# Adaptive-norm transformer block with norm-clipped attention and feed-forward layers

A Trainium2 kernel in raw Bass, and a series of changes to it. Each change is traced through the code, then its result is given.

The kernel treats two batch rows of 64 tokens as one tile of 128 partitions and runs T tiles through a software pipeline whose stages have lags L_A = 0 to L_G = 7. SP loads the modulation and gate rows and transposes the query and key rows, PE does the projections, scores and attention into PSUM, ACT does squares, exponentials and evacuations, DVE does scaling, softmax division and gating, and Pool does roots and small copies. Every engine walks the same slots, and in slot s a stage of lag L handles tile s - L. The engines are ordered by counting semaphores, most often one per event, with `after` skipping a wait whose count is zero or less. The gated attention output is kept in `g_all`, and a second phase over pairs of tiles does the feed-forward layers.

## The inputs

The reference program's inputs, by name, type and shape:

~~~text
x: float32 [128, 64, 256]
cond_1024: float32 [128, 256]
L0_cond_w_q: float32 [256, 256]
L0_cond_b_q: float32 [256]
L0_cond_w_k: float32 [256, 256]
L0_cond_b_k: float32 [256]
L0_cond_w_v: float32 [256, 256]
L0_cond_b_v: float32 [256]
L0_cond_w_o: float32 [256, 256]
L0_cond_b_o: float32 [256]
L0_cond_w_f1: float32 [256, 1024]
L0_cond_b_f1: float32 [1024]
L0_cond_w_f2: float32 [1024, 256]
L0_cond_b_f2: float32 [256]
L0_cond_w_ada: float32 [256, 1536]
L0_cond_b_ada: float32 [1536]
~~~

## The kernel

This version passes the check below. Parts that the changes do not touch are left out, as marked.

~~~python
import math
from contextlib import ExitStack
import numpy as np
import concourse.bass as bass
from concourse import mybir
F32 = mybir.dt.float32
BF16 = mybir.dt.bfloat16
F16 = mybir.dt.float16
ALU = mybir.AluOpType
ACT = mybir.ActivationFunctionType
AX = mybir.AxisListType
P = 128
EPS = 1e-7
EPS2 = 1e-14
LN_TINY = 1e-18
LN_EPS = 1e-6
MAX_ARG = float(np.float32(1.0 - 1e-5))
AM = 0.5 * math.log((1 + MAX_ARG) / (1 - MAX_ARG))
QK_UP = 64.0
SERIES_BELOW = 0.25
def _beta(a, b):
    return math.exp(math.lgamma(a) + math.lgamma(b) - math.lgamma(a + b))
def after(eng, sem, count):
    if isinstance(count, int) and count <= 0:
        return
    eng.wait_ge(sem, count)
def build(nc, x, cond, w_q, b_q, w_k, b_k, w_v, b_v, w_o, b_o, w_f1, b_f1, w_f2, b_f2, w_ada, b_ada, out):
    B, S, D = x.shape
    FF = w_f1.shape[1]
    H = 16
    HD = D // H
    C = D // P
    FC = FF // P
    TB = P // S
    T = B // TB
    HALF = T // 2
    RATIO = _beta(HD / 2, 0.5) / _beta(D / 2, 0.5)
    G = H // 2
    VW = HD + 1
    NF = 3 * H + 3
    SCALE = 1.0 / math.sqrt(HD)
    assert TB == 2 and C == 2 and H == 16 and HD == 16
    with ExitStack() as ctx:
        def sb(name, shape, dt=F32):
            return ctx.enter_context(nc.sbuf_tensor(name, shape, dt))
        def ps(name, shape):
            return ctx.enter_context(nc.psum_tensor(name, shape, F32))
        def sem(name):
            return ctx.enter_context(nc.semaphore(name))
        mod_dram = nc.dram_tensor("mod_rows", (B, 3 * D), F32).ap()
        mod2_dram = nc.dram_tensor("mod2_rows", (T // 2, TB, 2, 2 * D), F32).ap()
        gate2_dram = nc.dram_tensor("gate2_rows", (T // 2, TB, 2, D), F32).ap()
# ... lines 53 to 56 left out
        def scratch(n):
            at[0] += n
            return flat[:, at[0] - n:at[0]]
# ... lines 60 to 70 left out
        wqkv = sb("wqkv", [P, C, 3 * D])
        wo = sb("wo", [P, C, D])
        wff = sb("wff", [P, C, 2 * D])
        OUT_COLS = slice(P, P + D)
        NORM_COLS = slice(0, 4, 3)
        bqkv = sb("bqkv", [P, 3 * D])
        bo = sb("bo", [P, D])
        b2 = sb("b2", [P, D])
        ff_bias = sb("ff_bias", [P, 2 * D], BF16)
        ones16 = sb("ones16", [P, P], BF16)
        not_first = sb("not_first", [P, 2])
        bb = sb("bb", [P, 1])
        ident = sb("ident", [P, P])
# ... lines 84 to 128 left out
        xa = sb("xa", [P, 2, D])
        gates2 = (gate[:, :, :], bqkv[:, 0:2 * D].rearrange("p (j d) -> p j d", j=2))
        mod_b = sb("mod_b", [P, 2, 2 * D])
        mods2 = (mod[:, :, :], mod_b[:, :, :])
        qk4s = (qk4[:, :, :, :, :], mod_b[:, :, :].rearrange("p j n -> p (j n)").bitcast(F16).rearrange(
            "p (a h r d) -> p a h r d", a=2, h=H, r=4))
        lnx2 = (lnx, t)
        t2 = qkT[:, :, :, :].rearrange("p a g n -> p (a g n)").bitcast(F32).rearrange(
            "p (k j d) -> p k j d", k=2, j=2)
        t2T = qk4[:, :, :, :, :].rearrange("p a h r d -> p (a h r d)").bitcast(F32).rearrange(
            "p (k j c n) -> p k j c n", k=2, j=2, c=C)
        t2s = pT[:, :, :, :].rearrange("p e g n -> p (e g n)").rearrange("p (k j d) -> p k j d", k=2, j=2)
        bias_left = xa[:, :, :].rearrange("p j d -> p (j d)")
# ... lines 142 to 184 left out
        ln_taken = sem("ln_taken"); y0_ready = sem("y0_ready"); newton = sem("newton"); fac_ready = sem("fac_ready");
        qk_ready = sem("qk_ready"); high_ready = sem("high_ready"); low_ready = sem("low_ready"); again_ready = sem("again_ready"); v_ready = sem("v_ready")
        rows_begun = sem("rows_begun"); qkT_in = sem("qkT_in")
        s_psum = sem("s_psum"); p_ready = sem("p_ready")
        attend_begun = sem("attend_begun"); o_psum = sem("o_psum"); rden_ready = sem("rden_ready"); o_ready = sem("o_ready")
        oT_psum = sem("oT_psum"); oT_ready = sem("oT_ready")
        z_psum = sem("z_psum"); z_ready = sem("z_ready"); zg_ready = sem("zg_ready")
        xg_summed = sem("xg_summed"); z_squared = sem("z_squared"); zg_squared = sem("zg_squared")
        stats_kept = sem("stats_kept")
        factors_made = sem("factors_made"); alpha_made = sem("alpha_made"); sums_made = sem("sums_made")
        moment_step = sem("moment_step")
        mod2_in = [sem(f"mod2_in{k}") for k in range(2)]
        gate2_in = [sem(f"gate2_in{k}") for k in range(2)]
        bias_cleared = sem("bias_cleared"); bias_part = sem("bias_part")
        xa_ready = sem("xa_ready"); x1_ready = sem("x1_ready"); ln2_half = sem("ln2_half")
        t2_ready = sem("t2_ready"); t2_squared = sem("t2_squared"); rt2_ready = sem("rt2_ready"); ct2_ready = sem("ct2_ready")
        t2s_ready = sem("t2s_ready"); t2T_psum = sem("t2T_psum"); t2T_ready = sem("t2T_ready")
        ff_psum = sem("ff_psum"); qf_ready = sem("qf_ready"); hh_ready = sem("hh_ready"); rh_ready = sem("rh_ready"); ch_ready = sem("ch_ready")
        ff_ready = sem("ff_ready"); fg_ready = sem("fg_ready")
        ff_squared = sem("ff_squared"); fg_squared = sem("fg_squared"); xf_summed = sem("xf_summed")
# ... lines 205 to 210 left out
        def row(k):
            if k >= 26:
                return bn[:, :, :].rearrange("p t k -> p (t k)")[:, (k - 26) * T:(k - 25) * T]
            return arrays[:, k, :]
        x_t = x.rearrange("(t b) s d -> (b s) t d", b=TB)
        out_t = out.rearrange("(t b) s d -> (b s) t d", b=TB)
        def bcast(vec, n):
            return vec.rearrange("(a n) -> a n", a=1).broadcast_to([P, n])
        def mod_row(i, b, lo, hi):
            return mod_dram[bass.ds(TB * i + b, 1), lo:hi].broadcast_to([S, hi - lo])
        def pair_row(dram, i, b):
            row_ = dram[bass.ds(i, 1), b, :, :].rearrange("a j n -> a (j n)")
            return row_.broadcast_to([S, row_.shape[-1]])
        L_A, L_B, L_C, L_D, L_E, L_H, L_L, L_G = 0, 1, 2, 3, 4, 5, 6, 7
        FIRST = 8
        M_A, M_Q, M_B, M_N, M_P, M_D, M_O = 0, 1, 2, 6, 7, 8, 9
        TURN = 8
        GROUP = 4
        TAIL = 3
        FIN_STEPS = 15
        def run_slots(eng, slot, first, items, slots):
            for s in range(first):
                slot(s // 2, s % 2)
            with eng.Fori(first // 2, items // 2) as h:
                slot(h, 0)
                slot(h, 1)
            for s in range(items, slots):
                slot(s // 2, s % 2)
        def count(n):
            return min(n, T) if isinstance(n, int) else n
        def run_tiles(eng, slot):
            run_slots(eng, slot, FIRST, T, T + L_G)
        def run_pairs(eng, slot):
            for s in range(HALF + M_O):
                slot(s // TURN, s % TURN)
        def on(h, off, lag, items=T):
            return not isinstance(h, int) or 0 <= 2 * h + off - lag < items
        def at_start(h, off):
            return isinstance(h, int) and h == 0 and off == 0
        def on2(h, off, lag):
            return not isinstance(h, int) or 0 <= TURN * h + off - lag < HALF
        def on_sum(h, off, lag):
            return not isinstance(h, int) or 0 <= TURN * h + off - lag < HALF - TAIL
        def group_at(h, off, lag):
            if (off - lag) % GROUP or not on2(h, off, lag):
                return None
            return (TURN // GROUP) * h + (off - lag) // GROUP
        def parity(off, lag):
            return ((off - lag) % TURN) // GROUP
        block = ctx.enter_context(nc.Block())
        @block.sync
        def _(sp):
# ... lines 263 to 267 left out
                sp.dma_start(x_all[:, n * k:n * k + n, :], x_t[:, n * k:n * k + n, :]).then_inc(x_in[k], 16)
            for k, (w, b) in enumerate(((w_q, b_q), (w_k, b_k), (w_v, b_v))):
                sp.dma_start(wqkv[:, :, k * D:k * D + D], w.rearrange("(c p) n -> p c n", p=P)).then_inc(wqkv_in, 16)
                sp.dma_start(bqkv[:, k * D:k * D + D], bcast(b, D)).then_inc(wqkv_in, 16)
            for e in range(2):
                sp.dma_start(wo[:, e, :], w_o.rearrange("(g e d) n -> e g d n", e=2, d=HD)[e]).then_inc(rows_in, 16)
            sp.dma_start(bo[:, :], bcast(b_o, D)).then_inc(rows_in, 16)
            sp.dma_start(b2[:, :], bcast(b_f2, D)).then_inc(rows_in, 16)
            sp.wait_ge(mod_stored, 16)
            def slot(h, off):
                if on(h, off, L_A):
                    i, k = 2 * h + off, off % 2
                    after(sp, t_ready, i - 1)
                    for b in range(TB):
                        sp.dma_start(mod[S * b:S * b + S, k, :], mod_row(i, b, 0, 2 * D)).then_inc(mod_in[k], 16)
                if on(h, off, L_H):
                    i, k = 2 * h + off - L_H, (off - L_H) % 2
                    sp.wait_ge(again_ready, 2 * i + 2)
                    after(sp, s_psum, i)
                    sp.sem_inc(rows_begun, 1)
                    sp.dma_start(qkT[:, :, :, :].rearrange("p a g n -> p (a g) n"),
                                 qk4s[k].rearrange("p a h r d -> p (a h r d)"), transpose=True).then_inc(qkT_in, 16)
                if on(h, off, L_L):
                    i, k = 2 * h + off - L_L, (off - L_L) % 2
                    after(sp, zg_ready, i - 1)
                    for b in range(TB):
                        sp.dma_start(gate[S * b:S * b + S, k, :], mod_row(i, b, 2 * D, 3 * D)).then_inc(gate_in[k], 16)
            run_tiles(sp, slot)
            def slot2(h, off):
                if on2(h, off, M_A):
# ... lines 298 to 316 left out
            sp.wait_ge(t_ready, T)
            sp.wait_ge(zg_ready, T)
            sp.wait_ge(u_ready, T)
            sp.wait_ge(o_psum, T)
# ... lines 321 to 323 left out
        def _(pool):
            pool.memset(ident[:, :], 0.0).then_inc(ident_made, 1)
            pool.wait_ge(ident_made, 1)
            pool.affine_select(out=ident[:, :], in_=ident[:, :], compare_op=ALU.not_equal, fill=1.0,
# ... lines 328 to 333 left out
            pool.memset(c_lim[:, 2:3], 1.0)
            pool.memset(c_three[:, :], 3.0)
            pool.memset(c_mhalf[:, :], -0.5)
            pool.memset(c_tiny[:, :], LN_TINY).then_inc(consts_made, 1)
            pool.memset(ff_bias[:, :], 0.0).then_inc(bias_cleared, 1)
            pool.memset(ones16[:, :], 1.0).then_inc(bias_cleared, 1)
            pool.wait_ge(consts_made, 1)
            pool.memset(v[:, :, :, :], 1.0).then_inc(ones_set, 1)
            def token_root(i, k):
                pool.wait_ge(t_squared, i + 1)
                after(pool, ct_ready, i - 1)
                pool.tensor_tensor(rt[:, k:k + 1], ss_t[:, k:k + 1], c_mhalf[:, 0:1], ALU.pow).then_inc(rt_ready, 1)
            def head_roots(i):
# ... lines 347 to 352 left out
                pool.wait_ge(newton, 4 * i + 2)
                pool.tensor_tensor(nw[:, 2, :], nw[:, 1, :], c_three[:, :], ALU.subtract).then_inc(newton, 1)
                pool.wait_ge(newton, 4 * i + 3)
                pool.tensor_tensor(nw[:, 3, :], nw[:, 2, :], y0[:, :], ALU.mult).then_inc(newton, 1)
# ... lines 357 to 359 left out
            def scale_v(i, k):
# ... lines 361 to 363 left out
                pool.tensor_tensor(v[:, k, :, 0:HD], u[:, k, 2 * D:3 * D].rearrange("p (h d) -> p h d", d=HD),
                                   fac[:, 2 * H:3 * H].unsqueeze(2).broadcast_to([P, H, HD]), ALU.mult).then_inc(v_ready, 1)
            def low_parts(i, k):
                pool.wait_ge(high_ready, i + 1)
# ... lines 368 to 371 left out
                pool.tensor_tensor(low, qk[:, :].rearrange("p (a h d) -> p a h d", a=2, d=HD), big[:, :, :, 0, :],
                                   ALU.subtract).then_inc(low_ready, 1)
            def keep_stats(i, k):
                pool.wait_ge(z_squared, i + 1)
                pool.wait_ge(zg_squared, i + 1)
                pool.wait_ge(xg_summed, i + 1)
                pool.tensor_copy(stats[:, bass.ds(i, 1), :].rearrange("p a n -> p (a n)"), st[:, k, :]).then_inc(stats_kept, 1)
            def slot(h, off):
                if on(h, off, L_C):
                    token_root(2 * h + off - L_C, (off - L_C) % 2)
                if on(h, off, L_E):
                    low_parts(2 * h + off - L_E, (off - L_E) % 2)
                    scale_v(2 * h + off - L_E, (off - L_E) % 2)
                if on(h, off, L_D):
                    head_roots(2 * h + off - L_D)
                if on(h, off, L_G):
                    keep_stats(2 * h + off - L_G, (off - L_G) % 2)
            run_tiles(pool, slot)
            def token_roots2(i):
                pool.wait_ge(t2_squared, 2 * i + 2)
                after(pool, ct2_ready, i)
                pool.tensor_tensor(rt2[:, :], ss2[:, :], c_mhalf[:, 0:2], ALU.pow).then_inc(rt2_ready, 1)
            def inner_roots(i):
                pool.wait_ge(hh_ready, i + 1)
                after(pool, ch_ready, i)
                pool.tensor_tensor(rh[:, :], hh[:, :], c_mhalf[:, 0:2], ALU.pow).then_inc(rh_ready, 1)
            def output_roots(g, q):
                pool.wait_ge(ff_squared, 2 * GROUP * g + 2 * GROUP)
                after(pool, fin_step, FIN_STEPS * (g - 1) + 1)
                pool.tensor_tensor(rf[:, :], fst[:, q, 0, :], c_mhalf[:, :], ALU.pow).then_inc(rf_ready, 1)
            def norm_roots(g):
                pool.wait_ge(fin_step, FIN_STEPS * g + 4)
                pool.tensor_tensor(ina[:, :], fin[:, 3, :], c_mhalf[:, :], ALU.pow).then_inc(ina_ready, 1)
# ... lines 405 to 433 left out
        def _(act):
# ... lines 435 to 442 left out
            act.activation(ada[:, 0:4 * D], p_qkv[:, :], ACT.Copy).then_inc(ada_made, 1)
            act.activation(ada[:, 4 * D:6 * D], p_oz[:, :], ACT.Copy).then_inc(ada_made, 1)
            act.wait_ge(ada_made, 2)
            act.dma_start(mod_dram[:, :], ada[:, 0:3 * D]).then_inc(mod_stored, 16)
# ... lines 447 to 457 left out
            def elementwise(f, src, dst):
                asked[0] += 1
                act.wait_ge(vec_asks, asked[0])
                act.activation(row(dst), row(src), f).then_inc(act_answers, 1)
# ... lines 462 to 469 left out
            for m in range(C):
                act.activation(wff[:, m, OUT_COLS], p_s[:, m * 512:m * 512 + D], ACT.Copy).then_inc(ffw_made, 1)
                act.activation(wff[:, m, 3 * P * m:3 * P * m + P], s_bank[2 + m][:, m * P:m * P + P], ACT.Copy).then_inc(ffw_made, 1)
            act.activation(wff[:, 0, 3 * P:4 * P], s_bank[2][:, P:2 * P], ACT.Copy, scale=2.0).then_inc(ffw_made, 1)
            act.activation(bias_left[0:3, OUT_COLS], p_oz[0:3, 0:D], ACT.Copy).then_inc(ffw_made, 1)
            act.activation(bias_left[0:3, :].rearrange("p (b n) -> p b n", n=P)[:, NORM_COLS, :],
                           p_oz[0:3, D:2 * D].rearrange("p (b n) -> p b n", n=P), ACT.Copy, scale=2.0).then_inc(ffw_made, 1)
            def high_parts(i, k):
                act.wait_ge(qk_ready, 2 * i + 2)
                after(act, qkT_in, 16 * (i - 1))
                act.activation(qk4s[k][:, :, :, 0, :], qk[:, :].rearrange("p (a h d) -> p a h d", a=2, d=HD), ACT.Copy).then_inc(high_ready, 1)
            def evac_oT(i):
                act.wait_ge(oT_psum, i + 1)
                after(act, z_psum, i)
                act.activation(oT[:, :, :, :].rearrange("p e b s -> p b e s"), p_oz[:, 0:D].rearrange("p (b e s) -> p b e s", b=TB, e=2),
                               ACT.Copy).then_inc(oT_ready, 1)
            def evac_tT(i, k):
                act.wait_ge(tT_psum, i + 1)
                after(act, qkv_psum, i - 1)
                act.activation(tT[:, k, :, :].rearrange("p c n -> p (c n)"), p_t[:, 0:D], ACT.Copy).then_inc(tT_ready, 1)
            def square_u(i, k):
                act.wait_ge(u_ready, i + 1)
                after(act, heads_summed, i)
                act.activation(usq[:, :], u[:, k, :], ACT.Square).then_inc(u_squared, 1)
            def square_t(i, k):
                act.wait_ge(t_ready, i + 1)
                after(act, rt_ready, i - 1)
                after(act, t_squared, i)
                act.activation(junk[:, 0, :], t[:, :], ACT.Square, accum_out=ss_t[:, k:k + 1]).then_inc(t_squared, 1)
            def inverse_norms(i):
                act.wait_ge(rows_summed, i + 1)
                after(act, y0_ready, i)
                act.activation(lnh[:, :], hs[:, :], ACT.Ln, bias=c_tiny[:, 0:1]).then_inc(ln_taken, 1)
                act.wait_ge(ln_taken, i + 1)
                after(act, roots_ready, i)
                act.activation(y0[:, :], lnh[:, :], ACT.Exp, scale=-0.5).then_inc(y0_ready, 1)
            def square_z(i, k):
                act.wait_ge(z_ready, i + 1)
                after(act, stats_kept, i - 1)
                after(act, z_squared, i)
                act.activation(junk[:, 1, :], z[:, :], ACT.Square, accum_out=st[:, k, 0:1]).then_inc(z_squared, 1)
            def square_zg(i, k):
                act.wait_ge(zg_ready, i + 1)
                after(act, zg_squared, i)
                act.activation(junk[:, 2, :], g_all[:, bass.ds(i, 1), :].rearrange("p a d -> p (a d)"),
                               ACT.Square, accum_out=st[:, k, 3:4]).then_inc(zg_squared, 1)
            def exp_scores(i):
                act.wait_ge(s_psum, i + 1)
                after(act, o_psum, i)
                act.activation(pT[:, :, :, :].rearrange("p e g n -> p (e g n)"), p_s[:, :],
                               ACT.Exp, scale=SCALE / (QK_UP * QK_UP)).then_inc(p_ready, 1)
            def slot(h, off):
                if on(h, off, L_D):
                    square_u(2 * h + off - L_D, (off - L_D) % 2)
                if on(h, off, L_B):
                    evac_tT(2 * h + off - L_B, (off - L_B) % 2)
                if on(h, off, L_G):
                    square_z(2 * h + off - L_G, (off - L_G) % 2)
                if on(h, off, L_E):
                    high_parts(2 * h + off - L_E, (off - L_E) % 2)
                if on(h, off, L_A):
                    square_t(2 * h + off - L_A, (off - L_A) % 2)
                if on(h, off, L_D):
                    inverse_norms(2 * h + off - L_D)
                if on(h, off, L_L):
                    evac_oT(2 * h + off - L_L)
                if on(h, off, L_H):
                    exp_scores(2 * h + off - L_H)
                if on(h, off, L_G):
                    square_zg(2 * h + off - L_G, (off - L_G) % 2)
# ... lines 540 to 555 left out
            def square_t2(i, j, k):
# ... lines 557 to 559 left out
                after(act, t2_squared, n - 1)
                act.activation(junk2[:, 0, j, :], t2[:, k, j, :], ACT.Square, accum_out=ss2[:, j:j + 1]).then_inc(t2_squared, 1)
            def clip_rows(i, j, k):
                act.wait_ge(ct2_ready, i + 1)
# ... lines 564 to 566 left out
            def evac_t2T(i, k):
                act.wait_ge(t2T_psum, i + 1)
                after(act, ff_psum, 2 * (i - 1))
                act.activation(t2T[:, k, :, :, :].rearrange("p j c n -> p (j c n)"), p_t[:, :], ACT.Copy).then_inc(t2T_ready, 1)
            def square_ff(i, j, q, col):
                n = 2 * i + j
                act.wait_ge(ff_ready, n + 1)
                after(act, ff_squared, n - 1)
                act.activation(junk2[:, 1, j, :], ff[:, j, :], ACT.Square, accum_out=fst[:, q, 0, col + j:col + j + 1]).then_inc(ff_squared, 1)
            def square_fg(i, j, r, q, col):
                n = 2 * i + j
                act.wait_ge(fg_ready, n + 1)
                after(act, fg_squared, n - 1)
                act.activation(junk2[:, 2, j, :], fgs[r][:, j, :], ACT.Square, accum_out=fst[:, q, 1, col + j:col + j + 1]).then_inc(fg_squared, 1)
            def tanh_norm(g):
                act.wait_ge(fin_step, FIN_STEPS * g + 5)
                act.activation(th[:, :], fin[:, 4, :], ACT.Tanh).then_inc(th_ready, 1)
# ... lines 584 to 590 left out
            def evac_out(i, k):
                act.wait_ge(out_psum, i + 1)
                act.activation(x_all[:, bass.ds(2 * i, 2), :].rearrange("p a d -> p (a d)"), s_bank[2 + k][:, :], ACT.Copy).then_inc(out_ready, 1)
# ... lines 594 to 623 left out
        def _(pe):
# ... lines 625 to 628 left out
            pe.wait_ge(b1_in, 16)
            pe.transpose(p_t[:, D:D + FC], b1row, ident[0:FC, 0:FC]).then_inc(condT_psum, 1)
            pe.wait_ge(w1_in, 16)
            for k in range(FC // 2):
                after(pe, w1T_made, k - 1)
                for m in range(4):
                    fc, c = 2 * k + m // 2, m % 2
                    mm = pe.transpose(s_bank[2 + k % 2][:, m * P:m * P + P], w1[:, c, fc * P:fc * P + P], ident[:, :])
                mm.then_inc(w1T_psum, 1)
            pe.wait_ge(wada_in, 16)
            pe.wait_ge(scale_plus, 2)
# ... lines 640 to 642 left out
            for n, bank in enumerate((p_qkv[:, 0:512], p_qkv[:, 512:1024], p_oz[:, :])):
                for c in range(C):
                    pe.matmul(bank, condT[:, c, :], wada[:, c, n * 512:n * 512 + 512], start=c == 0, stop=False)
                mm = pe.matmul(bank, one_row, bada[:, n * 512:n * 512 + 512], start=False, stop=True)
            mm.then_inc(ada_psum, 1)
            pe.wait_ge(w1T_made, FC // 2)
            pe.wait_ge(w2_in, 16)
            pe.wait_ge(b1rep_made, 2)
            pe.wait_ge(ada_made, 2)
            def inner_sum(dst, lhs, rhs):
                for fc in range(FC):
                    mm = pe.matmul(dst, lhs(fc), rhs(fc), start=fc == 0, stop=fc == FC - 1)
                return mm
# ... lines 656 to 663 left out
            pe.wait_ge(wqkv_in, 96)
            pe.wait_ge(rows_in, 64)
            def transpose_t(i):
                pe.wait_ge(t_ready, i + 1)
                after(pe, tT_ready, i)
                for c in range(C):
                    mm = pe.transpose(p_t[:, c * P:c * P + P], t[:, c * P:c * P + P], ident[:, :])
                mm.then_inc(tT_psum, 1)
            def output_waits(i):
                pe.wait_ge(o_ready, i + 1)
                after(pe, z_ready, i)
            def transpose_o(i):
                for b in range(TB):
                    mm = pe.transpose(p_oz[:, b * P:b * P + P], o[:, b, :, :].rearrange("p g d -> p (g d)"), ident[:, :])
                mm.then_inc(oT_psum, 1)
            def project_o(i):
                pe.wait_ge(oT_ready, i + 1)
                for c in range(C):
                    mm = pe.matmul(p_oz[:, 0:D], oT[:, c, :, :].rearrange("p b s -> p (b s)"), wo[:, c, :], start=c == 0, stop=c == C - 1)
                mm.then_inc(z_psum, 1)
            def scores_wait(i):
                pe.wait_ge(qkT_in, 16 * i + 16)
                after(pe, p_ready, i)
            def scores(i):
                for g in range(G):
                    for e in range(2):
                        rows = slice(64 * e, 64 * e + 64)
                        for b in range(TB):
                            tok = slice(S * b, S * b + S)
                            col = 512 * e + S * g
                            mm = pe.matmul(p_s[tok, col:col + S], qkT[rows, 1, g, tok], qkT[rows, 0, g, tok], start=True, stop=True,
                                           skip_group_check=True)
                mm.then_inc(s_psum, 1)
            def qkv(i, k, a):
                if a == 0:
                    pe.wait_ge(tT_ready, i + 1)
                    after(pe, u_ready, i)
                for c in range(C):
                    mm = pe.matmul(p_qkv[:, a * D:a * D + D], tT[:, k, c, :], wqkv[:, c, a * D:a * D + D], start=c == 0, stop=c == C - 1)
                return mm
            def attend(i, k):
                pe.wait_ge(p_ready, i + 1)
                pe.wait_ge(v_ready, i + 1)
                after(pe, o_ready, i)
                pe.sem_inc(attend_begun, 1)
                for g in range(G):
                    for b in range(TB):
                        keys = slice(S * b, S * b + S)
                        for e in range(2):
                            col = 512 * b + g * VW
                            mm = pe.matmul(p_o[S * e:S * e + S, col:col + VW], pT[keys, e, g, :], v[keys, k, 2 * g + e, :],
                                           start=True, stop=True, skip_group_check=True)
                mm.then_inc(o_psum, 1)
            def slot(h, off):
                if isinstance(h, int) and 2 * h + off == 2:
                    pe.wait_ge(ffw_made, 8)
                if on(h, off, L_B):
                    transpose_t(2 * h + off - L_B)
                if on(h, off, L_C):
                    i, k = 2 * h + off - L_C, (off - L_C) % 2
                    qkv(i, k, 0)
                    qkv(i, k, 1)
                if on(h, off, L_L):
                    attend(2 * h + off - L_L, (off - L_L) % 2)
                if on(h, off, L_C):
                    qkv(i, k, 2).then_inc(qkv_psum, 1)
                if on(h, off, L_L):
                    output_waits(2 * h + off - L_L)
                if on(h, off, L_H):
                    scores_wait(2 * h + off - L_H)
                if on(h, off, L_L):
                    transpose_o(2 * h + off - L_L)
                if on(h, off, L_H):
                    scores(2 * h + off - L_H)
                if on(h, off, L_L):
                    project_o(2 * h + off - L_L)
            run_tiles(pe, slot)
            def transpose_t2(i, k):
                pe.wait_ge(t2s_ready, 2 * i + 2)
                after(pe, t2T_ready, i)
                for m in range(4):
                    mm = pe.transpose(p_t[:, m * P:m * P + P], t2s[:, k, m // 2, (m % 2) * P:(m % 2) * P + P], ident[:, :])
                mm.then_inc(t2T_psum, 1)
            def inner_start(i, k):
                after(pe, qf_ready, 2 * (i - 1))
                after(pe, ff_ready, 2 * (i - 1))
                for j in range(2):
                    pe.matmul((p_qkv, p_s)[k][:, 512 * j:512 * j + 512], ones16[:, :], ff_bias[:, :], start=True, stop=False)
            def inner(i, j, k):
                pe.wait_ge(t2T_ready, i + 1)
                for c in range(C):
                    mm = pe.matmul((p_qkv, p_s)[k][:, 512 * j + c * P:512 * j + 512], t2T[:, k, j, c, :], wff[:, c, c * P:2 * D],
                                   start=False, stop=c == C - 1)
                mm.then_inc(ff_psum, 1)
            def add_up(i, k, r):
                pe.wait_ge(diag_ready, 4 * i + 4)
                pe.wait_ge(fg_ready, 2 * i + 2)
                after(pe, out_ready, i - 1)
                for j in range(2):
# ... lines 763 to 766 left out
                    mm = pe.matmul(acc, diags[k][j][1], fgs[r][:, j, :], start=False, stop=True)
                mm.then_inc(out_psum, 1)
            def slot2(h, off):
                slots = TURN * h + off
# ... lines 771 to 782 left out
        def _(dve):
# ... lines 784 to 787 left out
            dve.wait_ge(b1rep_made, 1)
            dve.tensor_copy(b1rep, b1col.unsqueeze(2).broadcast_to([P, FC, P])).then_inc(b1rep_made, 1)
            dve.wait_ge(bada_in, 16)
            for n in (1, 4):
                dve.tensor_scalar(bada[:, n * D:n * D + D], bada[:, n * D:n * D + D], 1.0, None, ALU.add).then_inc(scale_plus, 1)
            n = T // 8
            for k in range(8):
# ... lines 795 to 800 left out
            def step(ins):
                ins.then_inc(vec_step, 1)
                steps[0] += 1
                dve.wait_ge(vec_step, steps[0])
            def tt(dst, a, b, f):
                step(dve.tensor_tensor(row(dst), row(a), row(b), f))
# ... lines 807 to 811 left out
            def stt(dst, a, s1, b, f1_, f2_):
                step(dve.scalar_tensor_tensor(out=row(dst), in0=row(a), scalar=s1, in1=row(b), op0=f1_, op1=f2_))
            def ask():
                dve.drain().then_inc(vec_asks, 1)
                asks[0] += 1
            def take():
                dve.wait_ge(act_answers, asks[0])
# ... lines 819 to 848 left out
            def scale_of_norm(dst):
                take_rsq(W4)
                tt(dst, W12, W4, ALU.mult)
            def tile_of(big, i):
                return big[:, bass.ds(i, 1), :].rearrange("p a d -> p (a d)")
            def modulate(i, k, half):
                dve.wait_ge(mod_in[k], 32 * half + 32)
                after(dve, t_ready, i)
                dve.scalar_tensor_tensor(out=lnx[:, :], in0=tile_of(x_all, i), scalar=arrays[:, MEAN, bass.ds(i, 1)],
                                         in1=mod[:, k, D:2 * D], op0=ALU.subtract, op1=ALU.mult).then_inc(ln_half, 1)
            dve.wait_ge(bn_done, T)
            part = lambda k: bn[:, :, k]
# ... lines 861 to 878 left out
            dve.wait_ge(wqkv_in, 96)
            dve.wait_ge(rows_in, 64)
            dve.wait_ge(ones_set, 1)
            dve.wait_ge(mod_stored, 16)
            dve.wait_ge(ada_stored, 64)
            def split_ff_bias():
                bias, left = ff_bias[0:3, :], bias_left[0:3, :]
                dve.wait_ge(ffw_made, 8)
                dve.tensor_scalar(not_first[:, 0:1], ident[:, 0:1], 1.0, None, ALU.subtract).then_inc(bias_part, 1)
                dve.wait_ge(bias_part, 1)
                dve.tensor_tensor(not_first[:, 1:2], not_first[:, 0:1], ident[:, 1:2], ALU.add).then_inc(bias_part, 1)
                dve.wait_ge(bias_cleared, 2)
                dve.wait_ge(bias_part, 2)
                for n in range(2):
                    dve.tensor_copy(bias, left).then_inc(bias_part, 1)
                    dve.wait_ge(bias_part, 2 * n + 3)
                    dve.scalar_tensor_tensor(out=left, in0=bias, scalar=not_first[0:3, n:n + 1], in1=left,
                                             op0=ALU.mult, op1=ALU.add).then_inc(bias_part, 1)
                    dve.wait_ge(bias_part, 2 * n + 4)
                dve.tensor_copy(bias, left).then_inc(ff_bias_made, 1)
            def shift_t(i, k):
                dve.wait_ge(ln_half, i + 1)
                after(dve, tT_psum, i)
                after(dve, t_squared, i)
                dve.scalar_tensor_tensor(out=t[:, :], in0=lnx[:, :], scalar=arrays[:, R1, bass.ds(i, 1)],
                                         in1=mod[:, k, 0:D], op0=ALU.mult, op1=ALU.add).then_inc(t_ready, 1)
            def clip_t(i, k):
                dve.wait_ge(rt_ready, i + 1)
                after(dve, u_ready, i - 1)
                dve.tensor_scalar(ct[:, k:k + 1], rt[:, k:k + 1], AM, 1.0, ALU.mult, ALU.min).then_inc(ct_ready, 1)
            def project(i, k):
                dve.wait_ge(qkv_psum, i + 1)
                dve.wait_ge(ct_ready, i + 1)
                after(dve, qk_ready, 2 * i - 2)
                after(dve, v_ready, i - 1)
                after(dve, u_squared, i - 1)
                dve.scalar_tensor_tensor(out=u[:, k, :], in0=p_qkv[:, 0:3 * D], scalar=ct[:, k:k + 1],
                                         in1=bqkv[:, :], op0=ALU.mult, op1=ALU.add).then_inc(u_ready, 1)
            def sum_squares(i):
                dve.wait_ge(u_squared, i + 1)
                after(dve, roots_ready, i)
                dve.tensor_reduce(hs[:, 0:3 * H], usq[:, :].rearrange("p (a d) -> p a d", d=HD), AX.X, ALU.add).then_inc(heads_summed, 1)
            def sum_rows(i):
                dve.wait_ge(heads_summed, i + 1)
                dve.tensor_reduce(hs[:, 3 * H:NF], hs[:, 0:3 * H].rearrange("p (a h) -> p a h", h=H), AX.X, ALU.add).then_inc(rows_summed, 1)
            def softmax_sums(i):
                dve.wait_ge(o_psum, i + 1)
                after(dve, o_ready, i)
                dve.reciprocal(rden[:, :, :], p_oh[:, :, :, HD]).then_inc(rden_ready, 1)
            def normalise(i):
                dve.wait_ge(rden_ready, i + 1)
                after(dve, oT_psum, i)
                dve.tensor_tensor(o[:, :, :, :], p_oh[:, :, :, 0:HD],
                                  rden[:, :, :].unsqueeze(3).broadcast_to([P, TB, G, HD]), ALU.mult).then_inc(o_ready, 1)
            def add_bo(i):
                dve.wait_ge(z_psum, i + 1)
                after(dve, z_squared, i)
                after(dve, zg_ready, i)
                dve.tensor_tensor(z[:, :], p_oz[:, 0:D], bo[:, :], ALU.add).then_inc(z_ready, 1)
            def gate_z(i, k, half):
                dve.wait_ge(z_ready, i + 1)
                dve.wait_ge(gate_in[k], 32 * half + 32)
                after(dve, stats_kept, i - 1)
                dve.scalar_tensor_tensor(out=tile_of(g_all, i), in0=z[:, :], scalar=1.0, in1=gate[:, k, :],
                                         op0=ALU.mult, op1=ALU.mult, accum_out=st[:, k, 1:2]).then_inc(zg_ready, 1)
            def dot_x(i, k):
                dve.wait_ge(zg_ready, i + 1)
                after(dve, xg_summed, i)
                dve.scalar_tensor_tensor(out=junk[:, 3, :], in0=tile_of(x_all, i), scalar=1.0, in1=tile_of(g_all, i),
                                         op0=ALU.mult, op1=ALU.mult, accum_out=st[:, k, 2:3]).then_inc(xg_summed, 1)
            def limit(i):
                dve.wait_ge(roots_ready, i + 1)
                after(dve, fac_ready, i)
                dve.tensor_tensor(rlim[:, :], roots[:, 3 * H:NF], c_lim[:, :], ALU.min).then_inc(rlim_ready, 1)
            def factors(i):
# ... lines 954 to 956 left out
                dve.tensor_tensor(fac[:, :].rearrange("p (a h) -> p a h", a=3),
                                  roots[:, 0:3 * H].rearrange("p (a h) -> p a h", a=3),
                                  rlim[:, :].unsqueeze(2).broadcast_to([P, 3, H]), ALU.min).then_inc(fac_ready, 1)
            def scale_qk(i, k):
                dve.wait_ge(fac_ready, i + 1)
                after(dve, low_ready, i)
                for a in range(2):
                    part = slice(a * D, a * D + D)
                    dve.tensor_tensor(qk[:, part].rearrange("p (h d) -> p h d", d=HD), u[:, k, part].rearrange("p (h d) -> p h d", d=HD),
                                      fac[:, a * H:a * H + H].unsqueeze(2).broadcast_to([P, H, HD]), ALU.mult).then_inc(qk_ready, 1)
            def repeat_parts(i, k):
                dve.wait_ge(high_ready, i + 1)
# ... lines 969 to 973 left out
            def slot(h, off):
                if on(h, off, L_E):
                    limit(2 * h + off - L_E)
                if on(h, off, L_A) and not at_start(h, off):
                    modulate(2 * h + off - L_A, (off - L_A) % 2, h + (off - L_A) // 2)
                if on(h, off, L_E):
                    factors(2 * h + off - L_E)
                    scale_qk(2 * h + off - L_E, (off - L_E) % 2)
                if on(h, off, L_A):
                    shift_t(2 * h + off - L_A, (off - L_A) % 2)
                if on(h, off, L_D):
                    sum_squares(2 * h + off - L_D)
                    sum_rows(2 * h + off - L_D)
                if on(h, off, L_L):
                    softmax_sums(2 * h + off - L_L)
                if on(h, off, L_C):
                    clip_t(2 * h + off - L_C, (off - L_C) % 2)
                if on(h, off, L_L):
                    normalise(2 * h + off - L_L)
                if on(h, off, L_E):
                    repeat_parts(2 * h + off - L_E, (off - L_E) % 2)
                if on(h, off, L_C):
                    project(2 * h + off - L_C, (off - L_C) % 2)
                if on(h, off, L_G):
                    gate_z(2 * h + off - L_G, (off - L_G) % 2, h + (off - L_G) // 2)
                    dot_x(2 * h + off - L_G, (off - L_G) % 2)
                if isinstance(h, int) and 2 * h + off == T + L_L - 1:
                    split_ff_bias()
                if on(h, off, L_L):
                    add_bo(2 * h + off - L_L)
            for s in range(T + L_G):
                slot(s // 2, s % 2)
            def first_sum(i, j):
                n = 2 * i + j
                dve.wait_ge(xa_ready, n + 1)
                g = tile_of(g_all, n)
                dve.scalar_tensor_tensor(out=g, in0=g, scalar=arrays[:, BETA, bass.ds(n, 1)], in1=xa[:, j, :],
                                         op0=ALU.mult, op1=ALU.add).then_inc(x1_ready, 1)
            def scale_t2(i, j, k, half):
                n = 2 * i + j
                dve.wait_ge(mod2_in[k], 32 * half + 32)
                dve.wait_ge(x1_ready, n + 1)
                after(dve, t2_ready, n - 1)
                dve.scalar_tensor_tensor(out=lnx2[j][:, :], in0=tile_of(g_all, n), scalar=arrays[:, MEAN1, bass.ds(n, 1)],
                                         in1=mods2[k][:, j, D:2 * D], op0=ALU.subtract, op1=ALU.mult).then_inc(ln2_half, 1)
            dve.wait_ge(stats_kept, T)
            sm = lambda k: stats[:, :, k]
# ... lines 1021 to 1081 left out
            def clip_t2(i, k):
                dve.wait_ge(rt2_ready, i + 1)
                after(dve, t2s_ready, 2 * (i - 1))
                dve.tensor_scalar(ct2[:, k, :], rt2[:, :], AM, 1.0, ALU.mult, ALU.min).then_inc(ct2_ready, 1)
# ... lines 1086 to 1093 left out
            def inner_norm(i):
                dve.wait_ge(qf_ready, 2 * i + 2)
                after(dve, rh_ready, i)
                dve.tensor_scalar(hh[:, :], qf[:, :], bb[:, 0:1], 0.0, ALU.add, ALU.max).then_inc(hh_ready, 1)
            def inner_factors(i):
                dve.wait_ge(rh_ready, i + 1)
                after(dve, ff_ready, 2 * i)
                dve.tensor_scalar(ch[:, :], rh[:, :], AM, 1.0, ALU.mult, ALU.min).then_inc(ch_ready, 1)
# ... lines 1102 to 1120 left out
            def fin_op(g, k, ins):
                ins.then_inc(fin_step, 1)
                dve.wait_ge(fin_step, FIN_STEPS * g + (k + 1))
# ... lines 1124 to 1133 left out
            def output_root(g):
                dve.wait_ge(ina_ready, g + 1)
                fin_op(g, 4, dve.tensor_tensor(fin[:, 4, :], fin[:, 3, :], ina[:, :], ALU.mult))
# ... lines 1137 to 1208 left out
_WEIGHTS = ["w_q", "b_q", "w_k", "b_k", "w_v", "b_v", "w_o", "b_o", "w_f1", "b_f1", "w_f2", "b_f2", "w_ada", "b_ada"]
_INS = ["x", "cond_1024"] + ["L0_cond_" + n for n in _WEIGHTS]
def kernel(**inputs):
# ... lines 1212 to 1215 left out
    for name in _INS:
        a = np.ascontiguousarray(inputs[name])
        arrays[f"in_{name}"] = a
        args.append(nc.dram_tensor(f"in_{name}", a.shape, mybir.dt.from_np(a.dtype), kind="ExternalInput").ap())
    out = nc.dram_tensor("out", inputs["x"].shape, F32, kind="ExternalOutput").ap()
# ... lines 1221 to 1224 left out
~~~

## The check

Each version is built for the chip and then run in the instruction-level simulator with its race detector on. The run must end, and the outputs must be finite and agree with the reference within bounds. A version can fail by a data race (a PSUM bank conflict among them), a semaphore race, a deadlock, NaN or inf, wrong values, a read of memory that it has not written, or a refusal by the build. The simulator fills memory that was never written with NaN and refuses most reads of bytes that still belong to an earlier tile.

## Change 1, to the kernel above

~~~diff
--- before.py
+++ after.py
@@ -132,6 +132,8 @@
         mods2 = (mod[:, :, :], mod_b[:, :, :])
         qk4s = (qk4[:, :, :, :, :], mod_b[:, :, :].rearrange("p j n -> p (j n)").bitcast(F16).rearrange(
             "p (a h r d) -> p a h r d", a=2, h=H, r=4))
+        qkTs = (qkT[:, :, :, :], g_all[:, T - 4:T, :].rearrange("p t d -> p (t d)").bitcast(F16).rearrange(
+            "p (a g n) -> p a g n", a=2, g=G))
         lnx2 = (lnx, t)
         t2 = qkT[:, :, :, :].rearrange("p a g n -> p (a g n)").bitcast(F32).rearrange(
             "p (k j d) -> p k j d", k=2, j=2)
@@ -247,6 +249,8 @@
             return not isinstance(h, int) or 0 <= 2 * h + off - lag < items
         def at_start(h, off):
             return isinstance(h, int) and h == 0 and off == 0
+        def last_tile(h, off, lag):
+            return isinstance(h, int) and 2 * h + off - lag == T - 1
         def on2(h, off, lag):
             return not isinstance(h, int) or 0 <= TURN * h + off - lag < HALF
         def on_sum(h, off, lag):
@@ -283,9 +287,10 @@
                 if on(h, off, L_H):
                     i, k = 2 * h + off - L_H, (off - L_H) % 2
                     sp.wait_ge(again_ready, 2 * i + 2)
-                    after(sp, s_psum, i)
+                    if last_tile(h, off, L_H):
+                        sp.wait_ge(s_psum, i)
                     sp.sem_inc(rows_begun, 1)
-                    sp.dma_start(qkT[:, :, :, :].rearrange("p a g n -> p (a g) n"),
+                    sp.dma_start(qkTs[0 if last_tile(h, off, L_H) else k].rearrange("p a g n -> p (a g) n"),
                                  qk4s[k].rearrange("p a h r d -> p (a h r d)"), transpose=True).then_inc(qkT_in, 16)
                 if on(h, off, L_L):
                     i, k = 2 * h + off - L_L, (off - L_L) % 2
@@ -684,14 +689,14 @@
             def scores_wait(i):
                 pe.wait_ge(qkT_in, 16 * i + 16)
                 after(pe, p_ready, i)
-            def scores(i):
+            def scores(i, rows_of):
                 for g in range(G):
                     for e in range(2):
                         rows = slice(64 * e, 64 * e + 64)
                         for b in range(TB):
                             tok = slice(S * b, S * b + S)
                             col = 512 * e + S * g
-                            mm = pe.matmul(p_s[tok, col:col + S], qkT[rows, 1, g, tok], qkT[rows, 0, g, tok], start=True, stop=True,
+                            mm = pe.matmul(p_s[tok, col:col + S], rows_of[rows, 1, g, tok], rows_of[rows, 0, g, tok], start=True, stop=True,
                                            skip_group_check=True)
                 mm.then_inc(s_psum, 1)
             def qkv(i, k, a):
@@ -734,7 +739,7 @@
                 if on(h, off, L_L):
                     transpose_o(2 * h + off - L_L)
                 if on(h, off, L_H):
-                    scores(2 * h + off - L_H)
+                    scores(2 * h + off - L_H, qkTs[0 if last_tile(h, off, L_H) else (off - L_H) % 2])
                 if on(h, off, L_L):
                     project_o(2 * h + off - L_L)
             run_tiles(pe, slot)
@@ -938,6 +943,8 @@
             def gate_z(i, k, half):
                 dve.wait_ge(z_ready, i + 1)
                 dve.wait_ge(gate_in[k], 32 * half + 32)
+                if i >= T - 4:
+                    dve.wait_ge(s_psum, T - 2)
                 after(dve, stats_kept, i - 1)
                 dve.scalar_tensor_tensor(out=tile_of(g_all, i), in0=z[:, :], scalar=1.0, in1=gate[:, k, :],
                                          op0=ALU.mult, op1=ALU.mult, accum_out=st[:, k, 1:2]).then_inc(zg_ready, 1)
~~~

The change gives the transposed rows a second buffer, the last four tiles of `g_all`, and keeps SP's wait on `s_psum` for the last tile alone. Two things are to be checked: whether `scores` has finished with a buffer of `qkTs` before the next transpose into it, and whether each wait on `qkT_in` can be met only once its own tile's transpose has landed.

`qkTs` alternates by tile, so tile i + 2 overwrites the rows of tile i. Its transpose reads high parts that ACT writes in `high_parts` at slot i + 6. At slot i + 5 ACT has run `exp_scores` of tile i behind `act.wait_ge(s_psum, i + 1)`. Tile T - 1 goes to buffer 0, and SP first waits for `s_psum` to reach T - 1, which the `scores` of tile T - 2 supplies. `scores` has therefore finished with each buffer.

Every transpose adds 16 to the one semaphore `qkT_in`, and PE's wait for tile 0 is for 16. SP issues tile 0 at slot 5 and tile 1 at slot 6. Tile 1's `high_parts` skips its wait on `qkT_in`, whose count is 0, and precedes `exp_scores` of tile 0 in ACT's slot 5. Nothing in that path waits for tile 0's transpose, so both can be in flight.

The Trainium skill, "DMA: Bandwidth & Descriptors", says that engines post a DMA's increments independently, and that a second DMA's early ones can fill the first's count. PE's wait can pass with tile 0's rows incomplete: a semaphore race.

Verdict: it fails with a semaphore race.

Result: the version failed with a semaphore race.

~~~text
SemaphoreRace: SP (I-98) increments semaphore 165:qkT_in from 16 to 32 and is not ordered after PE (I-3060)'s wait for it >= 16, which can be met by SP (I-92) (incremented it to 16) and also by this update: on hardware the wait may pass after either.
~~~

## Change 2, to the kernel above

~~~diff
--- before.py
+++ after.py
@@ -132,6 +132,8 @@
         mods2 = (mod[:, :, :], mod_b[:, :, :])
         qk4s = (qk4[:, :, :, :, :], mod_b[:, :, :].rearrange("p j n -> p (j n)").bitcast(F16).rearrange(
             "p (a h r d) -> p a h r d", a=2, h=H, r=4))
+        qkTs = (qkT[:, :, :, :], g_all[:, T - 4:T, :].rearrange("p t d -> p (t d)").bitcast(F16).rearrange(
+            "p (a g n) -> p a g n", a=2, g=G))
         lnx2 = (lnx, t)
         t2 = qkT[:, :, :, :].rearrange("p a g n -> p (a g n)").bitcast(F32).rearrange(
             "p (k j d) -> p k j d", k=2, j=2)
@@ -247,6 +249,8 @@
             return not isinstance(h, int) or 0 <= 2 * h + off - lag < items
         def at_start(h, off):
             return isinstance(h, int) and h == 0 and off == 0
+        def last_tile(h, off, lag):
+            return isinstance(h, int) and 2 * h + off - lag == T - 1
         def on2(h, off, lag):
             return not isinstance(h, int) or 0 <= TURN * h + off - lag < HALF
         def on_sum(h, off, lag):
@@ -283,9 +287,9 @@
                 if on(h, off, L_H):
                     i, k = 2 * h + off - L_H, (off - L_H) % 2
                     sp.wait_ge(again_ready, 2 * i + 2)
-                    after(sp, s_psum, i)
+                    after(sp, s_psum, i if last_tile(h, off, L_H) else i - 1)
                     sp.sem_inc(rows_begun, 1)
-                    sp.dma_start(qkT[:, :, :, :].rearrange("p a g n -> p (a g) n"),
+                    sp.dma_start(qkTs[0 if last_tile(h, off, L_H) else k].rearrange("p a g n -> p (a g) n"),
                                  qk4s[k].rearrange("p a h r d -> p (a h r d)"), transpose=True).then_inc(qkT_in, 16)
                 if on(h, off, L_L):
                     i, k = 2 * h + off - L_L, (off - L_L) % 2
@@ -684,14 +688,14 @@
             def scores_wait(i):
                 pe.wait_ge(qkT_in, 16 * i + 16)
                 after(pe, p_ready, i)
-            def scores(i):
+            def scores(i, rows_of):
                 for g in range(G):
                     for e in range(2):
                         rows = slice(64 * e, 64 * e + 64)
                         for b in range(TB):
                             tok = slice(S * b, S * b + S)
                             col = 512 * e + S * g
-                            mm = pe.matmul(p_s[tok, col:col + S], qkT[rows, 1, g, tok], qkT[rows, 0, g, tok], start=True, stop=True,
+                            mm = pe.matmul(p_s[tok, col:col + S], rows_of[rows, 1, g, tok], rows_of[rows, 0, g, tok], start=True, stop=True,
                                            skip_group_check=True)
                 mm.then_inc(s_psum, 1)
             def qkv(i, k, a):
@@ -734,7 +738,7 @@
                 if on(h, off, L_L):
                     transpose_o(2 * h + off - L_L)
                 if on(h, off, L_H):
-                    scores(2 * h + off - L_H)
+                    scores(2 * h + off - L_H, qkTs[0 if last_tile(h, off, L_H) else (off - L_H) % 2])
                 if on(h, off, L_L):
                     project_o(2 * h + off - L_L)
             run_tiles(pe, slot)
@@ -938,6 +942,8 @@
             def gate_z(i, k, half):
                 dve.wait_ge(z_ready, i + 1)
                 dve.wait_ge(gate_in[k], 32 * half + 32)
+                if i >= T - 4:
+                    dve.wait_ge(s_psum, T - 2)
                 after(dve, stats_kept, i - 1)
                 dve.scalar_tensor_tensor(out=tile_of(g_all, i), in0=z[:, :], scalar=1.0, in1=gate[:, k, :],
                                          op0=ALU.mult, op1=ALU.mult, accum_out=st[:, k, 1:2]).then_inc(zg_ready, 1)
~~~

The change alternates the transposed rows between `qkT` and the last four tiles of `g_all`, with SP's wait on `s_psum` one tile looser except at the last. Two things are to be checked: whether those tiles of `g_all` are free of other use while `qkTs` borrows them, and whether a count of `qkT_in` proves that the awaited tile's own transpose has landed.

`qkTs[1]` covers tiles T - 4 to T - 1 of `g_all`: 4 * 256 fp32 values are the 2 * 8 * 128 fp16 values of the rows. Odd tiles use it, and since tile T - 1 goes to buffer 0, the last user is tile T - 3. In the tile loop `gate_z` writes those tiles, now behind `dve.wait_ge(s_psum, T - 2)`, a count that the `scores` of tile T - 3 completes. `square_zg` and `dot_x` read a tile only after its `zg_ready`. The loop's own use comes after the borrowing.

`qkT_in` is one semaphore that each transpose raises by 16, and PE awaits 16 * i + 16. Before the transpose of tile i, the last tile apart, SP now waits for `s_psum` >= i - 1, which covers `scores` of tile i - 2 and not PE's wait for tile i - 1. For tile 1 the count is 0 and `after` returns.

`high_parts` of tile 1 skips its wait on `qkT_in` too, so tiles 0 and 1 can be in flight together. The Trainium skill, "DMA: Bandwidth & Descriptors", says that increments of the later DMA can then satisfy the wait for the earlier. PE's wait for 16 does not prove that tile 0 landed: a semaphore race.

Verdict: it fails with a semaphore race.

Result: the version failed with a semaphore race.

~~~text
SemaphoreRace: SP (I-98) increments semaphore 165:qkT_in from 16 to 32 and is not ordered after PE (I-3067)'s wait for it >= 16, which can be met by SP (I-92) (incremented it to 16) and also by this update: on hardware the wait may pass after either.
~~~

## Change 3, to the kernel above

~~~diff
--- before.py
+++ after.py
@@ -287,8 +287,8 @@
                     sp.sem_inc(rows_begun, 1)
                     sp.dma_start(qkT[:, :, :, :].rearrange("p a g n -> p (a g) n"),
                                  qk4s[k].rearrange("p a h r d -> p (a h r d)"), transpose=True).then_inc(qkT_in, 16)
-                if on(h, off, L_L):
-                    i, k = 2 * h + off - L_L, (off - L_L) % 2
+                if on(h, off, L_H):
+                    i, k = 2 * h + off - L_H, (off - L_H) % 2
                     after(sp, zg_ready, i - 1)
                     for b in range(TB):
                         sp.dma_start(gate[S * b:S * b + S, k, :], mod_row(i, b, 2 * D, 3 * D)).then_inc(gate_in[k], 16)
~~~

The change has SP load the `gate` rows of a tile at lag `L_H` instead of `L_L`, one slot earlier. Two things are to be checked: whether SP's wait on `zg_ready` at the earlier slot can be met without anything SP issues after it, and whether each half of `gate` is free, and `gate_in` counted right, when the load is issued.

In slot s SP loads the `mod` rows of tile s, transposes tile s - 5, and then waits for `zg_ready` >= s - 6 before loading the gate rows of tile s - 5. That count needs `gate_z` of tile s - 7, which DVE runs in its own slot s. What SP feeds to that point is `mod_in` of tile s for `modulate`, `gate_in` of tile s - 7, and `qkT_in` of tile s - 6, which reaches `softmax_sums` through `scores`, `exp_scores` and `attend`. SP has issued all three before this wait. PE's slot s issues `attend` and the last `qkv` ahead of `scores_wait`, and that wait's transpose is also issued already. The wait can be met.

Half k = i % 2 of `gate` was last read by `gate_z` of tile i - 2, and `zg_ready` >= i - 1 means that it has finished. Tiles 0 and 1 have no earlier reader, and their counts, -1 and 0, are skipped.

Each tile adds 2 * 16 = 32 to `gate_in[k]`. `gate_z` of tile i - 2 has consumed the previous 32 before the next are issued, so `32 * half + 32` with half = i // 2 can be met only by the tile's own loads.

Verdict: it passes the check.

Result: the version passed the check.

## Change 4, to the kernel above

~~~diff
--- before.py
+++ after.py
@@ -671,7 +671,8 @@
                 mm.then_inc(tT_psum, 1)
             def output_waits(i):
                 pe.wait_ge(o_ready, i + 1)
-                after(pe, z_ready, i)
+                after(pe, z_squared, i)
+                after(pe, zg_ready, i)
             def transpose_o(i):
                 for b in range(TB):
                     mm = pe.transpose(p_oz[:, b * P:b * P + P], o[:, b, :, :].rearrange("p g d -> p (g d)"), ident[:, :])
~~~

The change makes `output_waits` on PE wait for `z_squared` and `zg_ready` of the previous tile instead of its `z_ready`. Two things are to be checked: whether `add_bo` has finished reading `p_oz` before `transpose_o` overwrites it, and whether `square_z` and `gate_z` of the previous tile can finish without anything PE issues after these waits.

`add_bo` of tile i - 1 reads `p_oz[:, 0:D]` and raises `z_ready` to i on completion. `square_z` of that tile starts behind `act.wait_ge(z_ready, i + 1)` and `gate_z` behind `dve.wait_ge(z_ready, i + 1)`, which for tile i - 1 both mean i. PE now waits for `z_squared` >= i and `zg_ready` >= i, so either count implies that `add_bo` has finished. `transpose_o` of tile i overwrites columns 0 to 255 only after that.

At PE's slot s the waits concern tile s - 7. ACT's `square_z` of that tile is in its slot s and needs `z_ready` from DVE's slot s - 1. DVE's `gate_z` is in its slot s, after `softmax_sums` and `project`. Those need `o_psum` from `attend` of tile s - 6 and `qkv_psum` from tile s - 2, and PE issues both ahead of `output_waits` in the same slot. `normalise` needs `oT_psum` of tile s - 7, and `add_bo` needed `z_psum` of tile s - 7, both from PE's slot s - 1.

Everything the two counts need from PE has been issued earlier. For tile 0 both counts are 0 and `after` skips them.

Verdict: it passes the check.

Result: the version passed the check.

## Change 5, on top of change 3

~~~diff
--- before.py
+++ after.py
@@ -74,7 +74,8 @@
         OUT_COLS = slice(P, P + D)
         NORM_COLS = slice(0, 4, 3)
         bqkv = sb("bqkv", [P, 3 * D])
-        bo = sb("bo", [P, D])
+        bo3 = sb("bo3", [P, D], BF16)
+        bo_left = g_all[0:3, T - 5, :]
         b2 = sb("b2", [P, D])
         ff_bias = sb("ff_bias", [P, 2 * D], BF16)
         ones16 = sb("ones16", [P, P], BF16)
@@ -188,14 +189,14 @@
         s_psum = sem("s_psum"); p_ready = sem("p_ready")
         attend_begun = sem("attend_begun"); o_psum = sem("o_psum"); rden_ready = sem("rden_ready"); o_ready = sem("o_ready")
         oT_psum = sem("oT_psum"); oT_ready = sem("oT_ready")
-        z_psum = sem("z_psum"); z_ready = sem("z_ready"); zg_ready = sem("zg_ready")
+        z_psum = sem("z_psum"); zg_ready = sem("zg_ready")
         xg_summed = sem("xg_summed"); z_squared = sem("z_squared"); zg_squared = sem("zg_squared")
         stats_kept = sem("stats_kept")
         factors_made = sem("factors_made"); alpha_made = sem("alpha_made"); sums_made = sem("sums_made")
         moment_step = sem("moment_step")
         mod2_in = [sem(f"mod2_in{k}") for k in range(2)]
         gate2_in = [sem(f"gate2_in{k}") for k in range(2)]
-        bias_cleared = sem("bias_cleared"); bias_part = sem("bias_part")
+        bias_cleared = sem("bias_cleared"); bo_part = sem("bo_part"); bo3_ready = sem("bo3_ready"); bias_part = sem("bias_part")
         xa_ready = sem("xa_ready"); x1_ready = sem("x1_ready"); ln2_half = sem("ln2_half")
         t2_ready = sem("t2_ready"); t2_squared = sem("t2_squared"); rt2_ready = sem("rt2_ready"); ct2_ready = sem("ct2_ready")
         t2s_ready = sem("t2s_ready"); t2T_psum = sem("t2T_psum"); t2T_ready = sem("t2T_ready")
@@ -271,7 +272,7 @@
                 sp.dma_start(bqkv[:, k * D:k * D + D], bcast(b, D)).then_inc(wqkv_in, 16)
             for e in range(2):
                 sp.dma_start(wo[:, e, :], w_o.rearrange("(g e d) n -> e g d n", e=2, d=HD)[e]).then_inc(rows_in, 16)
-            sp.dma_start(bo[:, :], bcast(b_o, D)).then_inc(rows_in, 16)
+            sp.dma_start(bo_left, b_o.rearrange("(a n) -> a n", a=1).broadcast_to([3, D])).then_inc(rows_in, 16)
             sp.dma_start(b2[:, :], bcast(b_f2, D)).then_inc(rows_in, 16)
             sp.wait_ge(mod_stored, 16)
             def slot(h, off):
@@ -337,6 +338,7 @@
             pool.memset(c_tiny[:, :], LN_TINY).then_inc(consts_made, 1)
             pool.memset(ff_bias[:, :], 0.0).then_inc(bias_cleared, 1)
             pool.memset(ones16[:, :], 1.0).then_inc(bias_cleared, 1)
+            pool.memset(bo3[:, :], 0.0).then_inc(bias_cleared, 1)
             pool.wait_ge(consts_made, 1)
             pool.memset(v[:, :, :, :], 1.0).then_inc(ones_set, 1)
             def token_root(i, k):
@@ -504,10 +506,10 @@
                 after(act, roots_ready, i)
                 act.activation(y0[:, :], lnh[:, :], ACT.Exp, scale=-0.5).then_inc(y0_ready, 1)
             def square_z(i, k):
-                act.wait_ge(z_ready, i + 1)
+                act.wait_ge(zg_ready, i + 1)
                 after(act, stats_kept, i - 1)
                 after(act, z_squared, i)
-                act.activation(junk[:, 1, :], z[:, :], ACT.Square, accum_out=st[:, k, 0:1]).then_inc(z_squared, 1)
+                act.activation(junk[:, 1, :], p_oz[:, D:2 * D], ACT.Square, accum_out=st[:, k, 0:1]).then_inc(z_squared, 1)
             def square_zg(i, k):
                 act.wait_ge(zg_ready, i + 1)
                 after(act, zg_squared, i)
@@ -671,7 +673,8 @@
                 mm.then_inc(tT_psum, 1)
             def output_waits(i):
                 pe.wait_ge(o_ready, i + 1)
-                after(pe, z_ready, i)
+                after(pe, z_squared, i)
+                after(pe, zg_ready, i)
             def transpose_o(i):
                 for b in range(TB):
                     mm = pe.transpose(p_oz[:, b * P:b * P + P], o[:, b, :, :].rearrange("p g d -> p (g d)"), ident[:, :])
@@ -930,16 +933,24 @@
                 after(dve, oT_psum, i)
                 dve.tensor_tensor(o[:, :, :, :], p_oh[:, :, :, 0:HD],
                                   rden[:, :, :].unsqueeze(3).broadcast_to([P, TB, G, HD]), ALU.mult).then_inc(o_ready, 1)
-            def add_bo(i):
+            def split_bo():
+                dve.wait_ge(bias_cleared, 3)
+                dve.tensor_scalar(not_first[:, 0:1], ident[:, 0:1], 1.0, None, ALU.subtract).then_inc(bo_part, 1)
+                dve.wait_ge(bo_part, 1)
+                dve.tensor_tensor(not_first[:, 1:2], not_first[:, 0:1], ident[:, 1:2], ALU.add).then_inc(bo_part, 1)
+                dve.wait_ge(bo_part, 2)
+                for n in range(2):
+                    dve.tensor_copy(bo3[0:3, :], bo_left).then_inc(bo_part, 1)
+                    dve.wait_ge(bo_part, 2 * n + 3)
+                    dve.scalar_tensor_tensor(out=bo_left, in0=bo3[0:3, :], scalar=not_first[0:3, n:n + 1], in1=bo_left,
+                                             op0=ALU.mult, op1=ALU.add).then_inc(bo_part, 1)
+                    dve.wait_ge(bo_part, 2 * n + 4)
+                dve.tensor_copy(bo3[0:3, :], bo_left).then_inc(bo3_ready, 1)
+            def gate_z(i, k, half):
                 dve.wait_ge(z_psum, i + 1)
-                after(dve, z_squared, i)
-                after(dve, zg_ready, i)
-                dve.tensor_tensor(z[:, :], p_oz[:, 0:D], bo[:, :], ALU.add).then_inc(z_ready, 1)
-            def gate_z(i, k, half):
-                dve.wait_ge(z_ready, i + 1)
                 dve.wait_ge(gate_in[k], 32 * half + 32)
                 after(dve, stats_kept, i - 1)
-                dve.scalar_tensor_tensor(out=tile_of(g_all, i), in0=z[:, :], scalar=1.0, in1=gate[:, k, :],
+                dve.scalar_tensor_tensor(out=tile_of(g_all, i), in0=p_oz[:, D:2 * D], scalar=1.0, in1=gate[:, k, :],
                                          op0=ALU.mult, op1=ALU.mult, accum_out=st[:, k, 1:2]).then_inc(zg_ready, 1)
             def dot_x(i, k):
                 dve.wait_ge(zg_ready, i + 1)
@@ -995,12 +1006,13 @@
                 if on(h, off, L_C):
                     project(2 * h + off - L_C, (off - L_C) % 2)
                 if on(h, off, L_G):
-                    gate_z(2 * h + off - L_G, (off - L_G) % 2, h + (off - L_G) // 2)
                     dot_x(2 * h + off - L_G, (off - L_G) % 2)
+                if s == 3:
+                    split_bo()
                 if isinstance(h, int) and 2 * h + off == T + L_L - 1:
                     split_ff_bias()
                 if on(h, off, L_L):
-                    add_bo(2 * h + off - L_L)
+                    gate_z(2 * h + off - L_L, (off - L_L) % 2, h + (off - L_L) // 2)
             for s in range(T + L_G):
                 slot(s // 2, s % 2)
             def first_sum(i, j):
~~~

The change removes `add_bo` and `z_ready`, splits the output bias into `bo3`, and has `gate_z` and `square_z` read `p_oz[:, D:2 * D]` directly. Two things are to be checked: whether `output_waits` holds PE off `p_oz` until both readers are done, and whether `project_o` leaves the projection plus bias in those columns before it increments `z_psum`.

The readers of `p_oz` in the loop, apart from `evac_oT`, are now `gate_z`, which raises `zg_ready`, and `square_z`, which starts after `zg_ready` and raises `z_squared`. For tile i, `output_waits` asks for both counts >= i, so both readers of tile i - 1 are done before `transpose_o` writes the bank. PE is held off.

`project_o` stands as in the version it starts from: two matmuls over `oT` and `wo` into `p_oz[:, 0:D]`, columns 0 to 255, the second raising `z_psum`. `bo3` is not an operand of either. `transpose_o` also writes columns 0 to 255 only. `gate_z` and `square_z` wait for the right events but read `p_oz[:, D:2 * D]`, columns 256 to 511.

Those columns were filled during setup. `start=c == 0` does not empty them: the Trainium skill, "PSUM — Partial Sum Buffer", says that the first matmul clears the bank's written-bits and leaves the data. Every tile therefore gates and squares the same finite setup leftovers. Neither the attention projection nor `b_o` reaches what `gate_z` writes to `g_all`, and the output is wrong.

Verdict: it gives wrong values.

Result: the version gave wrong values.

~~~text
output 0 (128, 64, 256): relative error 7.431e-01 (under 2e-2 is asked for); farthest at (98, 9, 2): 0.21261771023273468 for -0.2427186518907547
~~~
